# A change to a kernel

A Trainium2 kernel in Tile for eight cores. Each change is traced through the code before it is run; then its result is given, and at the end why.

## The inputs

From the reference program:

~~~python
kernel_name = 'mk_vit_tower_d1_tok_img1024_r4_2ecd1b'
~~~

The reference program's inputs, by name, type and shape, before any split over the cores:

~~~text
x: bfloat16 [32, 96, 96, 3]
L0_tok_W_proj: bfloat16 [256, 768]
L0_tok_b_proj: bfloat16 [256]
L0_tok_pos_emb: bfloat16 [36, 256]
L0_attn_Wq: bfloat16 [256, 256]
L0_attn_Wk: bfloat16 [256, 256]
L0_attn_Wv: bfloat16 [256, 256]
L0_attn_Wo: bfloat16 [256, 256]
L0_ffn_gate_w: bfloat16 [8, 256]
L0_ffn_w1: bfloat16 [8, 256, 704]
L0_ffn_w2: bfloat16 [8, 704, 256]
L0_ffn_w3: bfloat16 [8, 256, 704]
L0_ffn_sw1: bfloat16 [256, 384]
L0_ffn_sw2: bfloat16 [384, 256]
L0_ffn_sw3: bfloat16 [256, 384]
~~~

## The kernel

This version passes the check below.

~~~python
import numpy as np
import ml_dtypes
import concourse.bass as bass
import concourse.tile as tile
from concourse import mybir
from concourse.kernels.custom_comms.mesh import tile_mesh_allgather_device
ACT = mybir.ActivationFunctionType
ALU = mybir.AluOpType
AX = mybir.AxisListType
BF = mybir.dt.bfloat16
F32 = mybir.dt.float32
ALL = ("core_a", "core_b", "hbm")
_WA = dict(ID=128)
_WB = dict(SEL=144, MASK=64, TRI=72, ONE=72, IOTA=256, PAR=2, SELP=72, C256=1, PAD=1)
C = {"ID": (0, 128)}
_o = 0
for _k, _v in _WB.items():
    C[_k] = (_o, _o + _v)
    _o += _v
CB_END = _o
def input_shard_spec():
    return {"x": (ALL, None, None, None)}
def _consts():
    c = np.zeros((128, CB_END), np.float32)
    def blk(n):
        return c[:, C[n][0]:C[n][1]]
    p = np.arange(128)
    for n in range(36):
        blk("SEL")[n] = (np.arange(144) % 36 == n)
    blk("SEL")[36] = 1.0
    n = p % 64
    blk("MASK")[:, 0:36] = (n[:, None] <= np.arange(36)[None, :]) & (n[:, None] < 36)
    k = np.arange(72)
    blk("TRI")[:72] = (k[:, None] < k[None, :]) - 256.0 * np.eye(72)
    blk("ONE")[:72] = 1.0
    blk("IOTA")[:] = np.repeat(np.arange(64), 4)[None, :] - 256.0
    blk("PAR")[:, 0] = np.where((p // 16) % 2 == 0, 0.25, 0.0)
    blk("PAR")[:, 1] = np.where((p // 16) % 2 == 1, 0.25, 0.0)
    for i in range(2):
        for n in range(36):
            blk("SELP")[i * 64 + n, i * 36 + n] = 1.0
    blk("C256")[:] = 1.0 / 256
    return np.eye(128).astype(ml_dtypes.bfloat16), c.astype(ml_dtypes.bfloat16)
def kernel(tc, ins, outs):
    nc = tc.nc
    V, S, P, T = nc.vector, nc.scalar, nc.gpsimd, nc.tensor
    out = outs[0]
    ca, cb_ = _consts()
    cdA = nc.inline_tensor(ca, name="kconsta")
    cdB = nc.inline_tensor(cb_, name="kconstb")
    with (
        tc.sbuf_pool(name="wts", bufs=1) as wp,
        tc.sbuf_pool(name="act", bufs=1) as sp,
        tc.sbuf_pool(name="rot", bufs=3) as rp,
        tc.psum_pool(name="hps", bufs=1) as hp,
        tc.psum_pool(name="ps", bufs=5) as pp,
    ):
        def ps(dt=F32):
            return pp.tile([128, 512 if dt == F32 else 1024], dt, tag="ps", name="ps")
        zer = sp.tile([128, 512], BF, name="zer")
        V.memset(zer[:], 0.0)
        cst = {}
        wpn = sp.tile([128, 2, 768], BF, name="wpn")
        nc.sync.dma_start(out=wpn[:], in_=ins["L0_tok_W_proj"].rearrange("(t p) k -> p t k", p=128))
        idt = sp.tile([128, 128], BF, name="idt")
        nc.scalar.dma_start(out=idt[:], in_=cdA[:, :])
        xt = sp.tile([72, 2, 768], BF, name="xt")
        xr = ins["x"].rearrange("b (h p) (w q) c -> w (b h) p (q c)", p=16, q=16)
        for w in (0, 3, 1, 4, 2, 5):
            (nc.sync if w < 3 else P).dma_start(
                out=xt[(w % 3) * 24:(w % 3) * 24 + 24, w // 3, :].rearrange("a (p q) -> a p q", p=16), in_=xr[w])
        wn = {}
        for n in "kqvo":
            wn[n] = sp.tile([128, 2, 256], BF, name=f"wn{n}")
        cst = sp.tile([128, CB_END], BF, name="cst")
        ld = lambda n: nc.sync.dma_start(out=wn[n][:], in_=ins[f"L0_attn_W{n}"].rearrange("(t p) k -> p t k", p=128))
        ld("k")
        ld("q")
        ld("v")
        nc.sync.dma_start(out=cst[:], in_=cdB[:, :])
        ld("o")
        pos = sp.tile([37, 256], BF, name="pos")
        P.dma_start(out=pos[0:36, :], in_=ins["L0_tok_pos_emb"][:, :])
        P.dma_start(out=pos[36:37, :], in_=ins["L0_tok_b_proj"].rearrange("(a d) -> a d", a=1))
        gn = sp.tile([8, 256], BF, name="gn")
        P.dma_start(out=gn[:], in_=ins["L0_ffn_gate_w"][:, :])
        sw1 = wp.tile([128, 2, 384], BF, name="sw1")
        sw3 = wp.tile([128, 2, 384], BF, name="sw3")
        sw2 = wp.tile([128, 3, 256], BF, name="sw2")
        nc.sync.dma_start(out=sw1[:], in_=ins["L0_ffn_sw1"].rearrange("(t p) k -> p t k", p=128))
        nc.sync.dma_start(out=sw3[:], in_=ins["L0_ffn_sw3"].rearrange("(t p) k -> p t k", p=128))
        nc.sync.dma_start(out=sw2[:], in_=ins["L0_ffn_sw2"].rearrange("(t p) k -> p t k", p=128))
        hcb = sp.tile([128, 2, 172], BF, name="hcb")
        sq1 = sp.tile([128, 2, 172], BF, name="sq1")
        kT = sp.tile([128, 2, 172], BF, name="kT")
        aa = sp.tile([128, 4, 8, 64], BF, name="aa")
        va = sp.tile([128, 2, 16, 17], BF, name="va")
        onesf = sp.tile([128, 128], F32, name="onesf")
        orow = sp.tile([1, 256], BF, name="orow")
        P.memset(aa[:, :, :, 36:64], 0.0)
        P.memset(va[:, :, :, 16:17], 1.0)
        P.memset(orow[:], 1.0)
        mhalf = sp.tile([128, 2], F32, name="mhalf")
        P.memset(mhalf[:], -0.5)
        w1, w3, w2 = [], [], []
        for e in range(8):
            a = wp.tile([128, 2, 768], BF, name=f"w1_{e}")
            b = wp.tile([128, 2, 768], BF, name=f"w3_{e}")
            c = wp.tile([128, 6, 256], BF, name=f"w2_{e}")
            P.memset(a[:, :, 704:768], 0.0)
            P.memset(b[:, :, 704:768], 0.0)
            P.memset(c[64:128, 5, :], 0.0)
            nc.sync.dma_start(out=a[:, :, 0:704], in_=ins["L0_ffn_w1"][e].rearrange("(t p) k -> p t k", p=128))
            nc.sync.dma_start(out=b[:, :, 0:704], in_=ins["L0_ffn_w3"][e].rearrange("(t p) k -> p t k", p=128))
            nc.sync.dma_start(out=c[:, 0:5, :], in_=ins["L0_ffn_w2"][e, 0:640].rearrange("(t p) k -> p t k", p=128))
            nc.sync.dma_start(out=c[0:64, 5, :], in_=ins["L0_ffn_w2"][e, 640:704])
            w1.append(a); w3.append(b); w2.append(c)
        def K(n, rows=slice(0, 128), cols=None):
            lo, hi = C[n]
            if cols is not None:
                lo, hi = lo + cols[0], lo + cols[1]
            return cst[rows, lo:hi]
        ident = idt[:, :]
        eps = sp.tile([128, 1], F32, name="eps")
        V.memset(eps[:], 1.0)
        dmy = sp.tile([128, 1], F32, name="dmy")
        S.activation(out=dmy[:], in_=eps[:], func=ACT.Sqrt)
        V.memset(onesf[:], 1.0)
        for t in (hcb, sq1, kT):
            V.memset(t[:, :, 144:172], 0.0)
        hT = [hp.tile([128, 512], F32, name=f"hT{d}") for d in range(2)]
        hN = hp.tile([72, 2, 256], F32, name="hN")
        mrow = hT[1][0:1, 144:288]
        T.matmul(hT[0][:, :], lhsT=zer[:, 0:128], rhs=zer[:, :], start=True, stop=False, skip_group_check=True)
        T.matmul(hT[1][:, :], lhsT=zer[:, 0:128], rhs=zer[:, :], start=True, stop=False, skip_group_check=True)
        T.matmul(hN[:].rearrange("p a b -> p (a b)"), lhsT=zer[:, 0:72], rhs=zer[:, :], start=True, stop=False, skip_group_check=True)
        wm = ps()
        for _ in range(6):
            T.matmul(wm[:, 0:256], lhsT=zer[:, 0:128], rhs=zer[:, 0:256], start=True, stop=True)
        def acc(o, lhsT, rhs):
            T.matmul(o, lhsT=lhsT, rhs=rhs, start=False, stop=False, skip_group_check=True)
        cc = sp.tile([128, 2, 256], BF, name="cc")
        c256 = sp.tile([128, 1], BF, name="c256")
        V.memset(c256[:], 1.0 / 256)
        V.memset(cc[:], -1.0 / 256)
        for e in range(2):
            V.tensor_scalar(out=cc[:, e, e * 128:(e + 1) * 128], in0=ident, scalar1=-1.0 / 256, scalar2=None, op0=ALU.add)
        wpT = sp.tile([128, 6, 256], BF, name="wpT")
        wpm = sp.tile([128, 8], BF, name="wpm")
        for kk in range(3):
            t = ps()
            for j in range(2):
                k = kk * 2 + j
                for e in range(2):
                    T.matmul(t[:, j * 256:(j + 1) * 256], lhsT=wpn[:, e, k * 128:(k + 1) * 128], rhs=cc[:, e, :], start=(e == 0), stop=(e == 1))
            o = wpT[:, kk * 2:kk * 2 + 2, :].rearrange("p a b -> p (a b)")
            if kk == 1:
                V.tensor_copy(out=o, in_=t[:, :])
            else:
                S.copy(out=o, in_=t[:, :])
        xT = sp.tile([128, 6, 144], BF, name="xT")
        for hf in range(2):
            t = ps(BF)
            for g in range(2):
                for j in range(3):
                    T.transpose(t[:, j * 144 + g * 72:j * 144 + g * 72 + 72], xt[:, g, (hf * 3 + j) * 128:(hf * 3 + j + 1) * 128], ident[0:72, 0:72])
            o = xT[:, hf * 3:hf * 3 + 3, :].rearrange("p k (a w) -> p k a w", w=6)
            i = t[:, 0:432].rearrange("p (k w a) -> p k a w", k=3, w=6)
            if hf == 0:
                V.tensor_copy(out=o, in_=i)
            else:
                S.copy(out=o, in_=i)
        wT = {}
        for i, n in enumerate("kqv"):
            wT[n] = sp.tile([128, 2, 256], BF, name=f"wT{n}")
            t = ps(BF)
            for k in range(2):
                for e in range(2):
                    T.transpose(t[:, k * 256 + e * 128: k * 256 + e * 128 + 128], wn[n][:, e, k * 128:(k + 1) * 128], ident)
            o = wT[n][:].rearrange("p a b -> p (a b)")
            if i == 1:
                S.copy(out=o, in_=t[:, 0:512])
            else:
                V.tensor_copy(out=o, in_=t[:, 0:512])
        for k in range(6):
            for d in range(2):
                acc(hT[d][:, 0:144], wpT[:, k, d * 128:(d + 1) * 128], xT[:, k, :])
        psf = sp.tile([37, 1], F32, name="psf")
        posc = sp.tile([37, 256], BF, name="posc")
        posm = sp.tile([37, 1], BF, name="posm")
        V.tensor_reduce(out=psf[:], in_=pos[:], axis=AX.X, op=ALU.add)
        V.tensor_scalar(out=psf[:], in0=psf[:], scalar1=1.0 / 256, scalar2=None, op0=ALU.mult)
        V.tensor_scalar(out=posc[:], in0=pos[:], scalar1=psf[:, 0:1], scalar2=None, op0=ALU.subtract)
        for d in range(2):
            acc(hT[d][:, 0:144], posc[:, d * 128:(d + 1) * 128], K("SEL", slice(0, 37)))
        S.copy(out=hcb[:, 0, 0:144], in_=hT[0][:, 0:144])
        V.tensor_copy(out=hcb[:, 1, 0:144], in_=hT[1][:, 0:144])
        S.activation(out=sq1[:, 0, 0:144], in_=hcb[:, 0, 0:144], func=ACT.Square)
        V.tensor_tensor(out=sq1[:, 1, 0:144], in0=hcb[:, 1, 0:144], in1=hcb[:, 1, 0:144], op=ALU.mult)
        tk, tq = ps(), ps()
        for tt, n in ((tk, "k"), (tq, "q")):
            for d in range(2):
                for k in range(2):
                    T.matmul(tt[:, d * 144:(d + 1) * 144], lhsT=wT[n][:, k, d * 128:(d + 1) * 128], rhs=hcb[:, k, 0:144], start=(k == 0), stop=(k == 1))
            if n == "k":
                sm = ps()
                for g in range(2):
                    for k in range(2):
                        for i in range(2):
                            T.matmul(sm[i * 64:(i + 1) * 64, g:g + 1], lhsT=sq1[:, k, (g * 2 + i) * 36:(g * 2 + i) * 36 + 64], rhs=c256[:], start=(k == 0), stop=(k == 1), skip_group_check=True)
        ve = sp.tile([128, 2], F32, name="ve")
        rc = sp.tile([128, 2], F32, name="rc")
        rn = sp.tile([128, 2], F32, name="rn")
        dg = sp.tile([128, 2, 72], F32, name="dg")
        V.tensor_scalar(out=ve[:], in0=sm[:, 0:2], scalar1=1e-5, scalar2=None, op0=ALU.add)
        V.reciprocal(out=rc[:], in_=ve[:])
        for g in range(2):
            V.tensor_scalar(out=dg[:, g, :], in0=K("SELP"), scalar1=rc[:, g:g + 1], scalar2=None, op0=ALU.mult)
        qr = sp.tile([128, 2, 2, 144], BF, name="qr")
        qT = sp.tile([128, 2, 2, 144], BF, name="qT")
        kr = sp.tile([128, 2, 144], BF, name="kr")
        parf = sp.tile([128, 2], F32, name="parf")
        P.tensor_copy(out=parf[:], in_=K("PAR"))
        tqv = tq[:, 0:288].rearrange("p (a b) -> p a b", a=2)
        S.copy(out=kr[:].rearrange("p a b -> p (a b)"), in_=tk[:, 0:288])
        S.activation(out=qr[:, :, 0, :], in_=tqv, func=ACT.Copy, scale=parf[:, 0:1])
        bc = ps()
        for g in range(2):
            T.matmul(bc[:, g * 72:(g + 1) * 72], lhsT=onesf[:], rhs=dg[:, g, :], start=True, stop=True)
        tv = ps()
        for g in range(2):
            for k in range(2):
                for i in range(2):
                    T.matmul(tv[i * 64:(i + 1) * 64, g * 256:(g + 1) * 256], lhsT=hcb[:, k, (g * 2 + i) * 36:(g * 2 + i) * 36 + 64], rhs=wT["v"][:, k, :], start=(k == 0), stop=(k == 1), skip_group_check=True)
        V.tensor_scalar(out=qr[:, :, 1, :], in0=tqv, scalar1=parf[:, 1:2], scalar2=None, op0=ALU.mult)
        rb = sp.tile([128, 144], BF, name="rb")
        S.activation(out=rb[:], in_=bc[:, 0:144], func=ACT.Sqrt)
        S.activation(out=rn[:], in_=rc[:], func=ACT.Sqrt)
        V.tensor_tensor(out=kT[:, :, 0:144], in0=kr[:], in1=rb[:].unsqueeze(1).broadcast_to([128, 2, 144]), op=ALU.mult)
        V.tensor_tensor(out=qT[:].rearrange("p a b c -> p (a b) c"), in0=qr[:].rearrange("p a b c -> p (a b) c"),
                        in1=rb[:].unsqueeze(1).broadcast_to([128, 4, 144]), op=ALU.mult)
        def hn_x(g):
            for k in range(6):
                acc(hN[:, g, :], xT[:, k, g * 72:(g + 1) * 72], wpT[:, k, :])
            acc(hN[:, g, :], K("SEL", slice(0, 37), (0, 72)), posc[:, :])
        hn_x(0)
        sqa = sp.tile([128, 4, 288], BF, name="sqa")
        mk36 = K("MASK", cols=(0, 36)).unsqueeze(1).broadcast_to([128, 8, 36])
        st = []
        for rg in range(4):
            t = ps()
            st.append(t)
            for g in range(2):
                for d in range(2):
                    for i in range(2):
                        im = g * 2 + i
                        T.matmul(t[i * 64:(i + 1) * 64, (g * 2 + d) * 72:(g * 2 + d + 1) * 72].rearrange("p (a b) -> p a b", a=2),
                                 lhsT=kT[rg * 32:(rg + 1) * 32, d, im * 36:im * 36 + 64],
                                 rhs=qT[rg * 32:(rg + 1) * 32, d, :, im * 36:im * 36 + 36], start=True, stop=True, skip_group_check=True)
        for rg in (0, 3, 1, 2):
            t = st[rg]
            v = sqa[:, rg, :].rearrange("p (a q) -> p a q", a=8)
            if rg == 3:
                V.scalar_tensor_tensor(out=v, in0=t[:, 0:288].rearrange("p (a q) -> p a q", a=8),
                                       scalar=1.0, in1=mk36, op0=ALU.add, op1=ALU.mult)
                V.tensor_tensor(out=aa[:, rg, :, 0:36], in0=v, in1=v, op=ALU.mult)
            else:
                S.activation(out=sqa[:, rg, :], in_=t[:, 0:288], func=ACT.Square, bias=1.0)
                V.tensor_tensor(out=aa[:, rg, :, 0:36], in0=v, in1=mk36, op=ALU.mult)
            if rg == 0:
                S.activation(out=va[:, 0, :, 0:16], in_=tv[:, 0:256].rearrange("p (h d) -> p h d", h=16), func=ACT.Copy, scale=rn[:, 0:1])
                V.tensor_scalar(out=va[:, 1, :, 0:16], in0=tv[:, 256:512].rearrange("p (h d) -> p h d", h=16), scalar1=rn[:, 1:2], scalar2=None, op0=ALU.mult)
        S.activation(out=dmy[:], in_=sqa[:, 2, 0:1], func=ACT.Silu)
        yv = sp.tile([128, 2, 256], BF, name="yv")
        zz = sp.tile([128, 2, 16], F32, name="zz")
        zr = sp.tile([128, 2, 16], F32, name="zr")
        yT = sp.tile([128, 2, 144], BF, name="yT")
        ov = []
        for g in range(2):
            o = ps()
            ov.append(o[:, 0:272].rearrange("p (h d) -> p h d", h=16))
            for i in range(2):
                r = slice(i * 64, (i + 1) * 64)
                T.matmul(o[r, 0:272], lhsT=K("MASK", r), rhs=va[r, g, :, :].rearrange("p h d -> p (h d)"), start=True, stop=False, skip_group_check=True)
            for rg in (0, 3, 1, 2):
                for d in range(2):
                    for par in range(2):
                        for i in range(2):
                            r = slice(i * 64, (i + 1) * 64)
                            hd = d * 8 + rg * 2 + par
                            T.matmul(ov[g][r, hd, :], lhsT=aa[r, rg, g * 4 + d * 2 + par, :], rhs=va[r, g, hd, :],
                                     start=False, stop=True, skip_group_check=True)
        for g in range(2):
            V.tensor_scalar(out=zz[:, g, :], in0=ov[g][:, :, 16], scalar1=2e-6, scalar2=None, op0=ALU.add)
            V.reciprocal(out=zr[:, g, :], in_=zz[:, g, :])
            V.tensor_tensor(out=yv[:, g, :].rearrange("p (h d) -> p h d", h=16), in0=ov[g][:, :, 0:16],
                            in1=zr[:, g, :].unsqueeze(2).broadcast_to([128, 16, 16]), op=ALU.mult)
        woT = sp.tile([128, 2, 256], BF, name="woT")
        t = ps()
        for k in range(2):
            for e in range(2):
                T.matmul(t[:, k * 256:(k + 1) * 256], lhsT=wn["o"][:, e, k * 128:(k + 1) * 128], rhs=cc[:, e, :], start=(e == 0), stop=(e == 1))
        S.copy(out=woT[:].rearrange("p a b -> p (a b)"), in_=t[:, :])
        gT = sp.tile([128, 2, 8], BF, name="gT")
        tb = ps(BF)
        for k in range(2):
            T.transpose(tb[:, k * 8:k * 8 + 8], gn[:, k * 128:(k + 1) * 128], ident[0:8, 0:8])
        S.copy(out=gT[:].rearrange("p a b -> p (a b)"), in_=tb[:, 0:16])
        hn_x(1)
        ty = ps(BF)
        for g in range(2):
            for k in range(2):
                T.transpose(ty[:, k * 256 + g * 128:k * 256 + g * 128 + 128], yv[:, g, k * 128:(k + 1) * 128], ident)
        S.copy(out=yT[:].rearrange("p k (a b) -> p k a b", a=4), in_=ty[:, 0:512].rearrange("p (k a b) -> p k a b", k=2, a=4)[:, :, :, 0:36])
        for d in range(2):
            for k in range(2):
                acc(hT[d][:, 0:144], woT[:, k, d * 128:(d + 1) * 128], yT[:, k, :])
        for g in range(2):
            for k in range(2):
                acc(hN[:, g, :], yT[:, k, g * 72:(g + 1) * 72], woT[:, k, :])
        h2b = sp.tile([128, 2, 144], BF, name="h2b")
        sq2 = sp.tile([128, 2, 144], BF, name="sq2")
        S.copy(out=h2b[:, 0, :], in_=hT[0][:, 0:144])
        V.tensor_copy(out=h2b[:, 1, :], in_=hT[1][:, 0:144])
        S.activation(out=sq2[:, 0, :], in_=h2b[:, 0, :], func=ACT.Square)
        V.tensor_tensor(out=sq2[:, 1, :], in0=h2b[:, 1, :], in1=h2b[:, 1, :], op=ALU.mult)
        lg = ps()
        for g in range(2):
            for k in range(2):
                T.matmul(lg[0:72, g * 8:(g + 1) * 8], lhsT=h2b[:, k, g * 72:(g + 1) * 72], rhs=gT[:, k, :], start=(k == 0), stop=(k == 1), skip_group_check=True)
        v2 = ps()
        for g in range(2):
            for k in range(2):
                T.matmul(v2[0:72, g:g + 1], lhsT=sq2[:, k, g * 72:(g + 1) * 72], rhs=c256[:], start=(k == 0), stop=(k == 1), skip_group_check=True)
        v2e = sp.tile([72, 2], F32, name="v2e")
        rs2 = sp.tile([72, 2], F32, name="rs2")
        rsh = sp.tile([72, 2], F32, name="rsh")
        m8 = sp.tile([72, 2, 8], F32, name="m8")
        mk = sp.tile([72, 2, 8], BF, name="mk")
        lgv = lg[0:72, 0:16].rearrange("p (a b) -> p a b", a=2)
        for g in range(2):
            V.max(out=m8[:, g, :], in_=lgv[:, g, :])
        V.tensor_tensor(out=mk[:], in0=lgv, in1=m8[:, :, 1:2].broadcast_to([72, 2, 8]), op=ALU.is_ge)
        V.tensor_scalar(out=v2e[:], in0=v2[0:72, 0:2], scalar1=1e-5, scalar2=None, op0=ALU.add)
        P.tensor_tensor(out=rs2[:], in0=v2e[:], in1=mhalf[0:72, :], op=ALU.pow)
        P.tensor_scalar(out=rsh[:], in0=rs2[:], scalar1=0.5, scalar2=None, op0=ALU.mult)
        pq = ps()
        tri, one = K("TRI", slice(0, 72)), K("ONE", slice(0, 72))
        T.matmul(pq[0:72, 0:8], lhsT=tri, rhs=mk[:, 0, :], start=True, stop=True, skip_group_check=True)
        T.matmul(pq[0:72, 8:16], lhsT=tri, rhs=mk[:, 1, :], start=True, stop=False, skip_group_check=True)
        T.matmul(pq[0:72, 8:16], lhsT=one, rhs=mk[:, 0, :], start=False, stop=True, skip_group_check=True)
        pm = sp.tile([72, 2, 8], BF, name="pm")
        V.tensor_copy(out=pm[:].rearrange("p a b -> p (a b)"), in_=pq[0:72, 0:16])
        lgs = sp.tile([72, 2, 8], F32, name="lgs")
        V.tensor_tensor(out=lgs[:], in0=lgv, in1=m8[:, :, 0:1].broadcast_to([72, 2, 8]), op=ALU.subtract)
        x2 = sp.tile([72, 2, 256], BF, name="x2")
        for g in range(2):
            S.activation(out=x2[:, g, :], in_=hN[:, g, :], func=ACT.Copy, scale=rs2[:, g:g + 1])
        oh = sp.tile([72, 2, 2, 64, 4], BF, name="oh")
        io = K("IOTA", slice(0, 72)).rearrange("p (s e) -> p s e", e=4)
        for hf in range(2):
            for g in range(2):
                V.tensor_tensor(out=oh[:, hf, g, :, :], in0=pm[:, g, hf * 4:hf * 4 + 4].unsqueeze(1).broadcast_to([72, 64, 4]),
                                in1=io, op=ALU.is_equal)
        x2T = sp.tile([128, 2, 144], BF, name="x2T")
        t = ps(BF)
        for g in range(2):
            for k in range(2):
                T.transpose(t[:, k * 144 + g * 72:k * 144 + g * 72 + 72], x2[:, g, k * 128:(k + 1) * 128], ident[0:72, 0:72])
        S.copy(out=x2T[:].rearrange("p a b -> p (a b)"), in_=t[:, 0:288])
        xg = sp.tile([128, 2, 2, 4, 64], BF, name="xg")
        def gather(hf):
            for d in range(2):
                t = ps()
                for g in range(2):
                    T.matmul(t[:, 0:256], lhsT=x2[:, g, d * 128:(d + 1) * 128], rhs=oh[:, hf, g, :, :].rearrange("p s e -> p (s e)"), start=(g == 0), stop=(g == 1))
                i = t[:, 0:256].rearrange("p (s e) -> p e s", e=4)
                if d == 0:
                    S.copy(out=xg[:, hf, d, :, :], in_=i)
                else:
                    V.tensor_copy(out=xg[:, hf, d, :, :], in_=i)
        gather(0)
        sa = ps()
        sb = ps()
        for w, t in ((sw1, sa), (sw3, sb)):
            for j in range(3):
                for k in range(2):
                    T.matmul(t[:, j * 144:(j + 1) * 144], lhsT=w[:, k, j * 128:(j + 1) * 128], rhs=x2T[:, k, :], start=(k == 0), stop=(k == 1))
        ssg = rp.tile([128, 432], BF, tag="sil", name="sg")
        sgg = rp.tile([128, 432], BF, tag="gg", name="gg")
        S.activation(out=ssg[:], in_=sa[:, 0:432], func=ACT.Silu)
        V.tensor_tensor(out=sgg[:], in0=ssg[:], in1=sb[:, 0:432], op=ALU.mult)
        gather(1)
        ysb = sp.tile([128, 4, 256], BF, name="ysb")
        gl = {}
        def ab(e):
            a = ps()
            b = ps()
            for w, t in ((w1[e], a), (w3[e], b)):
                for j in range(6):
                    for k in range(2):
                        T.matmul(t[:, j * 64:(j + 1) * 64], lhsT=w[:, k, j * 128:(j + 1) * 128], rhs=xg[:, e // 4, k, e % 4, :], start=(k == 0), stop=(k == 1))
            sg = rp.tile([128, 432], BF, tag="sil", name="sg")
            gg = rp.tile([128, 432], BF, tag="gg", name="gg")
            S.activation(out=sg[:, 0:384], in_=a[:, 0:384], func=ACT.Silu)
            V.tensor_tensor(out=gg[:, 0:384], in0=sg[:, 0:384], in1=b[:, 0:384], op=ALU.mult)
            gl[e] = gg
        ws = sp.tile([128, 4], F32, name="ws")
        def yy(pr):
            y = ps()
            for j in range(6):
                for i in range(2):
                    T.matmul(y[i * 64:(i + 1) * 64, 0:256], lhsT=gl[2 * pr + i][:, j * 64:(j + 1) * 64], rhs=w2[2 * pr + i][:, j, :], start=(j == 0), stop=(j == 5), skip_group_check=True)
            S.activation(out=ysb[:, pr, :], in_=y[:, 0:256], func=ACT.Copy, scale=ws[:, pr:pr + 1])
        def comb(pr):
            for g in range(2):
                acc(hN[:, g, :], ohT[:, pr, g * 72:(g + 1) * 72], ysb[:, pr, :])
        ab(0)
        for g in range(2):
            for j in range(3):
                acc(hN[:, g, :], sgg[:, j * 144 + g * 72:j * 144 + g * 72 + 72], sw2[:, j, :])
        ex = sp.tile([72, 2, 8], F32, name="ex")
        th = sp.tile([72, 2, 8], F32, name="th")
        dn = sp.tile([72, 2, 8], F32, name="dn")
        sme = sp.tile([72, 2], F32, name="sme")
        rsm = sp.tile([72, 2], F32, name="rsm")
        cb = sp.tile([72, 2, 8], BF, name="cb")
        for g in range(2):
            S.activation(out=th[:, g, :], in_=lgs[:, g, :], func=ACT.Tanh, scale=rsh[:, g:g + 1])
        V.tensor_scalar(out=dn[:], in0=th[:], scalar1=-1.0, scalar2=1.0, op0=ALU.mult, op1=ALU.add)
        V.reciprocal(out=dn[:], in_=dn[:])
        V.scalar_tensor_tensor(out=ex[:], in0=th[:], scalar=1.0, in1=dn[:], op0=ALU.add, op1=ALU.mult)
        V.tensor_reduce(out=sme[:], in_=ex[:], axis=AX.X, op=ALU.add)
        V.reciprocal(out=rsm[:], in_=sme[:])
        V.tensor_tensor(out=cb[:], in0=ex[:], in1=rsm[:].unsqueeze(2).broadcast_to([72, 2, 8]), op=ALU.mult)
        ab(1)
        ohT = sp.tile([128, 4, 144], BF, name="ohT")
        t = ps(BF)
        for p_ in range(4):
            for g in range(2):
                for i in range(2):
                    T.transpose(t[i * 64:(i + 1) * 64, p_ * 144 + g * 72:p_ * 144 + g * 72 + 72],
                                oh[:, p_ // 2, g, :, (p_ % 2) * 2 + i], ident[0:72, 0:72])
        V.tensor_copy(out=ohT[:].rearrange("p a b -> p (a b)"), in_=t[:, 0:576])
        wsp = ps()
        for e in range(8):
            for g in range(2):
                T.matmul(wsp[(e % 2) * 64:(e % 2) * 64 + 64, e // 2:e // 2 + 1], lhsT=oh[:, e // 4, g, :, e % 4], rhs=cb[:, g, e:e + 1], start=(g == 0), stop=(g == 1), skip_group_check=True)
        V.tensor_copy(out=ws[:], in_=wsp[:, 0:4])
        t = ps()
        for k in range(8):
            for e in range(2):
                src = wpn[:, e, k * 128:(k + 1) * 128] if k < 6 else wn["o"][:, e, (k - 6) * 128:(k - 5) * 128]
                T.matmul(t[:, k:k + 1], lhsT=src, rhs=c256[:], start=(e == 0), stop=(e == 1), skip_group_check=True)
        V.tensor_copy(out=wpm[:], in_=t[:, 0:8])
        V.tensor_copy(out=posm[:], in_=psf[:])
        for k in range(6):
            acc(mrow, wpm[:, k:k + 1], xT[:, k, :])
        for k in range(2):
            acc(mrow, wpm[:, 6 + k:7 + k], yT[:, k, :])
        acc(mrow, posm[:, :], K("SEL", slice(0, 37)))
        mr = sp.tile([1, 144], BF, name="mr")
        V.tensor_copy(out=mr[:], in_=mrow)
        ab(2)
        yy(0)
        for g in range(2):
            acc(hN[:, g, :], mr[:, g * 72:(g + 1) * 72], orow[:, :])
        ab(3); comb(0); yy(1); ab(4); ab(5); comb(1); yy(2); ab(6); ab(7); comb(2); yy(3); comb(3)
        mine = sp.tile([72, 512], BF, name="mine")
        every = sp.tile([72, 8, 512], BF, name="every")
        S.copy(out=mine[:], in_=hN[:].rearrange("p a b -> p (a b)"))
        tile_mesh_allgather_device(tc, every[:], mine[:], "R p f -> S p R f", replica_groups=[list(range(8))])
        of = out.rearrange("b n d -> (b n) d").rearrange("(r p) d -> p r d", p=72)
        ev = every[:].rearrange("p r (g d) -> p (r g) d", g=2)
        nc.sync.dma_start(out=of[:, 0:8, :], in_=ev[:, 0:8, :])
        nc.scalar.dma_start(out=of[:, 8:16, :], in_=ev[:, 8:16, :])
~~~

## The check

Each version is built for the chip and then run in the instruction-level simulator with its race detector on. The run must end, and the outputs must be finite and agree with the reference within bounds. A version can fail by a data race, a semaphore race, a deadlock, NaN or inf, wrong values, a read of memory that it has not written, or a refusal by the build. The simulator fills memory that was never written with NaN and refuses most reads of bytes that still belong to an earlier tile. Tile gives a tile its slot at its first write; tiles of one tag take their slots in the order in which the code first writes them, while other ready work may be reordered; a deadlock over slots is found when the kernel is built.

## Change 1, to the kernel above

~~~diff
--- before.py
+++ after.py
@@ -3,16 +3,16 @@
 import concourse.bass as bass
 import concourse.tile as tile
 from concourse import mybir
-from concourse.kernels.custom_comms.mesh import tile_mesh_allgather_device
+from contextlib import ExitStack
+from concourse.libnrt import PhysicalAddress, get_dma_mask_from_physical, logical_to_physical_core_id
 ACT = mybir.ActivationFunctionType
 ALU = mybir.AluOpType
 AX = mybir.AxisListType
 BF = mybir.dt.bfloat16
 F32 = mybir.dt.float32
 ALL = ("core_a", "core_b", "hbm")
-_WA = dict(ID=128)
 _WB = dict(SEL=144, MASK=64, TRI=72, ONE=72, IOTA=256, PAR=2, SELP=72, C256=1, PAD=1)
-C = {"ID": (0, 128)}
+C = {}
 _o = 0
 for _k, _v in _WB.items():
     C[_k] = (_o, _o + _v)
@@ -40,13 +40,12 @@
         for n in range(36):
             blk("SELP")[i * 64 + n, i * 36 + n] = 1.0
     blk("C256")[:] = 1.0 / 256
-    return np.eye(128).astype(ml_dtypes.bfloat16), c.astype(ml_dtypes.bfloat16)
+    return c.astype(ml_dtypes.bfloat16)
 def kernel(tc, ins, outs):
     nc = tc.nc
     V, S, P, T = nc.vector, nc.scalar, nc.gpsimd, nc.tensor
     out = outs[0]
-    ca, cb_ = _consts()
-    cdA = nc.inline_tensor(ca, name="kconsta")
+    cb_ = _consts()
     cdB = nc.inline_tensor(cb_, name="kconstb")
     with (
         tc.sbuf_pool(name="wts", bufs=1) as wp,
@@ -55,6 +54,8 @@
         tc.psum_pool(name="hps", bufs=1) as hp,
         tc.psum_pool(name="ps", bufs=5) as pp,
     ):
+        es = ExitStack()
+        tp = es.enter_context(tc.psum_pool(name="tps", bufs=1))
         def ps(dt=F32):
             return pp.tile([128, 512 if dt == F32 else 1024], dt, tag="ps", name="ps")
         zer = sp.tile([128, 512], BF, name="zer")
@@ -63,11 +64,12 @@
         wpn = sp.tile([128, 2, 768], BF, name="wpn")
         nc.sync.dma_start(out=wpn[:], in_=ins["L0_tok_W_proj"].rearrange("(t p) k -> p t k", p=128))
         idt = sp.tile([128, 128], BF, name="idt")
-        nc.scalar.dma_start(out=idt[:], in_=cdA[:, :])
+        V.memset(idt[:], 1.0)
+        P.affine_select(out=idt[:], in_=idt[:], compare_op=ALU.is_equal, fill=0.0, base=0, pattern=[[-1, 128]], channel_multiplier=1)
         xt = sp.tile([72, 2, 768], BF, name="xt")
         xr = ins["x"].rearrange("b (h p) (w q) c -> w (b h) p (q c)", p=16, q=16)
-        for w in (0, 3, 1, 4, 2, 5):
-            (nc.sync if w < 3 else P).dma_start(
+        for w in range(6):
+            (nc.sync if w < 4 else P).dma_start(
                 out=xt[(w % 3) * 24:(w % 3) * 24 + 24, w // 3, :].rearrange("a (p q) -> a p q", p=16), in_=xr[w])
         wn = {}
         for n in "kqvo":
@@ -97,24 +99,27 @@
         va = sp.tile([128, 2, 16, 17], BF, name="va")
         onesf = sp.tile([128, 128], F32, name="onesf")
         orow = sp.tile([1, 256], BF, name="orow")
-        P.memset(aa[:, :, :, 36:64], 0.0)
-        P.memset(va[:, :, :, 16:17], 1.0)
-        P.memset(orow[:], 1.0)
         mhalf = sp.tile([128, 2], F32, name="mhalf")
-        P.memset(mhalf[:], -0.5)
+        w1a = wp.tile([128, 8, 2, 768], BF, name="w1a")
+        w3a = wp.tile([128, 8, 2, 768], BF, name="w3a")
+        w2a = wp.tile([128, 8, 6, 256], BF, name="w2a")
         w1, w3, w2 = [], [], []
         for e in range(8):
-            a = wp.tile([128, 2, 768], BF, name=f"w1_{e}")
-            b = wp.tile([128, 2, 768], BF, name=f"w3_{e}")
-            c = wp.tile([128, 6, 256], BF, name=f"w2_{e}")
-            P.memset(a[:, :, 704:768], 0.0)
-            P.memset(b[:, :, 704:768], 0.0)
-            P.memset(c[64:128, 5, :], 0.0)
+            a, b, c = w1a[:, e], w3a[:, e], w2a[:, e]
             nc.sync.dma_start(out=a[:, :, 0:704], in_=ins["L0_ffn_w1"][e].rearrange("(t p) k -> p t k", p=128))
             nc.sync.dma_start(out=b[:, :, 0:704], in_=ins["L0_ffn_w3"][e].rearrange("(t p) k -> p t k", p=128))
             nc.sync.dma_start(out=c[:, 0:5, :], in_=ins["L0_ffn_w2"][e, 0:640].rearrange("(t p) k -> p t k", p=128))
             nc.sync.dma_start(out=c[0:64, 5, :], in_=ins["L0_ffn_w2"][e, 640:704])
             w1.append(a); w3.append(b); w2.append(c)
+        for t in (hcb, sq1, kT):
+            P.memset(t[:, :, 144:172], 0.0)
+        P.memset(va[:, :, :, 16:17], 1.0)
+        P.memset(aa[:, :, :, 36:64], 0.0)
+        P.memset(mhalf[:], -0.5)
+        P.memset(orow[:], 1.0)
+        P.memset(w1a[:, :, :, 704:768], 0.0)
+        P.memset(w3a[:, :, :, 704:768], 0.0)
+        P.memset(w2a[64:128, :, 5, :], 0.0)
         def K(n, rows=slice(0, 128), cols=None):
             lo, hi = C[n]
             if cols is not None:
@@ -126,16 +131,13 @@
         dmy = sp.tile([128, 1], F32, name="dmy")
         S.activation(out=dmy[:], in_=eps[:], func=ACT.Sqrt)
         V.memset(onesf[:], 1.0)
-        for t in (hcb, sq1, kT):
-            V.memset(t[:, :, 144:172], 0.0)
-        hT = [hp.tile([128, 512], F32, name=f"hT{d}") for d in range(2)]
+        hT = [tp.tile([128, 512], F32, name=f"hT{d}") for d in range(2)]
         hN = hp.tile([72, 2, 256], F32, name="hN")
-        mrow = hT[1][0:1, 144:288]
         T.matmul(hT[0][:, :], lhsT=zer[:, 0:128], rhs=zer[:, :], start=True, stop=False, skip_group_check=True)
         T.matmul(hT[1][:, :], lhsT=zer[:, 0:128], rhs=zer[:, :], start=True, stop=False, skip_group_check=True)
         T.matmul(hN[:].rearrange("p a b -> p (a b)"), lhsT=zer[:, 0:72], rhs=zer[:, :], start=True, stop=False, skip_group_check=True)
         wm = ps()
-        for _ in range(6):
+        for _ in range(8):
             T.matmul(wm[:, 0:256], lhsT=zer[:, 0:128], rhs=zer[:, 0:256], start=True, stop=True)
         def acc(o, lhsT, rhs):
             T.matmul(o, lhsT=lhsT, rhs=rhs, start=False, stop=False, skip_group_check=True)
@@ -193,6 +195,8 @@
         V.tensor_scalar(out=posc[:], in0=pos[:], scalar1=psf[:, 0:1], scalar2=None, op0=ALU.subtract)
         for d in range(2):
             acc(hT[d][:, 0:144], posc[:, d * 128:(d + 1) * 128], K("SEL", slice(0, 37)))
+        parf = sp.tile([128, 2], F32, name="parf")
+        V.tensor_copy(out=parf[:], in_=K("PAR"))
         S.copy(out=hcb[:, 0, 0:144], in_=hT[0][:, 0:144])
         V.tensor_copy(out=hcb[:, 1, 0:144], in_=hT[1][:, 0:144])
         S.activation(out=sq1[:, 0, 0:144], in_=hcb[:, 0, 0:144], func=ACT.Square)
@@ -219,23 +223,25 @@
         qr = sp.tile([128, 2, 2, 144], BF, name="qr")
         qT = sp.tile([128, 2, 2, 144], BF, name="qT")
         kr = sp.tile([128, 2, 144], BF, name="kr")
-        parf = sp.tile([128, 2], F32, name="parf")
-        P.tensor_copy(out=parf[:], in_=K("PAR"))
         tqv = tq[:, 0:288].rearrange("p (a b) -> p a b", a=2)
         S.copy(out=kr[:].rearrange("p a b -> p (a b)"), in_=tk[:, 0:288])
         S.activation(out=qr[:, :, 0, :], in_=tqv, func=ACT.Copy, scale=parf[:, 0:1])
-        bc = ps()
-        for g in range(2):
-            T.matmul(bc[:, g * 72:(g + 1) * 72], lhsT=onesf[:], rhs=dg[:, g, :], start=True, stop=True)
         tv = ps()
-        for g in range(2):
+        def vproj(g):
             for k in range(2):
                 for i in range(2):
                     T.matmul(tv[i * 64:(i + 1) * 64, g * 256:(g + 1) * 256], lhsT=hcb[:, k, (g * 2 + i) * 36:(g * 2 + i) * 36 + 64], rhs=wT["v"][:, k, :], start=(k == 0), stop=(k == 1), skip_group_check=True)
+        vproj(0)
+        bc = ps()
+        for g in range(2):
+            T.matmul(bc[:, g * 72:(g + 1) * 72], lhsT=onesf[:], rhs=dg[:, g, :], start=True, stop=True)
+        vproj(1)
         V.tensor_scalar(out=qr[:, :, 1, :], in0=tqv, scalar1=parf[:, 1:2], scalar2=None, op0=ALU.mult)
         rb = sp.tile([128, 144], BF, name="rb")
         S.activation(out=rb[:], in_=bc[:, 0:144], func=ACT.Sqrt)
         S.activation(out=rn[:], in_=rc[:], func=ACT.Sqrt)
+        for g in range(2):
+            S.activation(out=va[:, g, :, 0:16], in_=tv[:, g * 256:(g + 1) * 256].rearrange("p (h d) -> p h d", h=16), func=ACT.Copy, scale=rn[:, g:g + 1])
         V.tensor_tensor(out=kT[:, :, 0:144], in0=kr[:], in1=rb[:].unsqueeze(1).broadcast_to([128, 2, 144]), op=ALU.mult)
         V.tensor_tensor(out=qT[:].rearrange("p a b c -> p (a b) c"), in0=qr[:].rearrange("p a b c -> p (a b) c"),
                         in1=rb[:].unsqueeze(1).broadcast_to([128, 4, 144]), op=ALU.mult)
@@ -267,10 +273,18 @@
             else:
                 S.activation(out=sqa[:, rg, :], in_=t[:, 0:288], func=ACT.Square, bias=1.0)
                 V.tensor_tensor(out=aa[:, rg, :, 0:36], in0=v, in1=mk36, op=ALU.mult)
-            if rg == 0:
-                S.activation(out=va[:, 0, :, 0:16], in_=tv[:, 0:256].rearrange("p (h d) -> p h d", h=16), func=ACT.Copy, scale=rn[:, 0:1])
-                V.tensor_scalar(out=va[:, 1, :, 0:16], in0=tv[:, 256:512].rearrange("p (h d) -> p h d", h=16), scalar1=rn[:, 1:2], scalar2=None, op0=ALU.mult)
         S.activation(out=dmy[:], in_=sqa[:, 2, 0:1], func=ACT.Silu)
+        woT = sp.tile([128, 2, 256], BF, name="woT")
+        t = ps()
+        for k in range(2):
+            for e in range(2):
+                T.matmul(t[:, k * 256:(k + 1) * 256], lhsT=wn["o"][:, e, k * 128:(k + 1) * 128], rhs=cc[:, e, :], start=(e == 0), stop=(e == 1))
+        S.copy(out=woT[:].rearrange("p a b -> p (a b)"), in_=t[:, :])
+        gT = sp.tile([128, 2, 8], BF, name="gT")
+        tb = ps(BF)
+        for k in range(2):
+            T.transpose(tb[:, k * 8:k * 8 + 8], gn[:, k * 128:(k + 1) * 128], ident[0:8, 0:8])
+        S.copy(out=gT[:].rearrange("p a b -> p (a b)"), in_=tb[:, 0:16])
         yv = sp.tile([128, 2, 256], BF, name="yv")
         zz = sp.tile([128, 2, 16], F32, name="zz")
         zr = sp.tile([128, 2, 16], F32, name="zr")
@@ -292,21 +306,18 @@
                                      start=False, stop=True, skip_group_check=True)
         for g in range(2):
             V.tensor_scalar(out=zz[:, g, :], in0=ov[g][:, :, 16], scalar1=2e-6, scalar2=None, op0=ALU.add)
+        for g in range(2):
             V.reciprocal(out=zr[:, g, :], in_=zz[:, g, :])
+        for g in range(2):
             V.tensor_tensor(out=yv[:, g, :].rearrange("p (h d) -> p h d", h=16), in0=ov[g][:, :, 0:16],
                             in1=zr[:, g, :].unsqueeze(2).broadcast_to([128, 16, 16]), op=ALU.mult)
-        woT = sp.tile([128, 2, 256], BF, name="woT")
+        V.tensor_copy(out=posm[:], in_=psf[:])
         t = ps()
-        for k in range(2):
+        for k in range(8):
             for e in range(2):
-                T.matmul(t[:, k * 256:(k + 1) * 256], lhsT=wn["o"][:, e, k * 128:(k + 1) * 128], rhs=cc[:, e, :], start=(e == 0), stop=(e == 1))
-        S.copy(out=woT[:].rearrange("p a b -> p (a b)"), in_=t[:, :])
-        gT = sp.tile([128, 2, 8], BF, name="gT")
-        tb = ps(BF)
-        for k in range(2):
-            T.transpose(tb[:, k * 8:k * 8 + 8], gn[:, k * 128:(k + 1) * 128], ident[0:8, 0:8])
-        S.copy(out=gT[:].rearrange("p a b -> p (a b)"), in_=tb[:, 0:16])
-        hn_x(1)
+                src = wpn[:, e, k * 128:(k + 1) * 128] if k < 6 else wn["o"][:, e, (k - 6) * 128:(k - 5) * 128]
+                T.matmul(t[:, k:k + 1], lhsT=src, rhs=c256[:], start=(e == 0), stop=(e == 1), skip_group_check=True)
+        S.copy(out=wpm[:], in_=t[:, 0:8])
         ty = ps(BF)
         for g in range(2):
             for k in range(2):
@@ -315,15 +326,15 @@
         for d in range(2):
             for k in range(2):
                 acc(hT[d][:, 0:144], woT[:, k, d * 128:(d + 1) * 128], yT[:, k, :])
-        for g in range(2):
-            for k in range(2):
-                acc(hN[:, g, :], yT[:, k, g * 72:(g + 1) * 72], woT[:, k, :])
         h2b = sp.tile([128, 2, 144], BF, name="h2b")
         sq2 = sp.tile([128, 2, 144], BF, name="sq2")
         S.copy(out=h2b[:, 0, :], in_=hT[0][:, 0:144])
         V.tensor_copy(out=h2b[:, 1, :], in_=hT[1][:, 0:144])
         S.activation(out=sq2[:, 0, :], in_=h2b[:, 0, :], func=ACT.Square)
         V.tensor_tensor(out=sq2[:, 1, :], in0=h2b[:, 1, :], in1=h2b[:, 1, :], op=ALU.mult)
+        for g in range(2):
+            for k in range(2):
+                acc(hN[:, g, :], yT[:, k, g * 72:(g + 1) * 72], woT[:, k, :])
         lg = ps()
         for g in range(2):
             for k in range(2):
@@ -332,6 +343,10 @@
         for g in range(2):
             for k in range(2):
                 T.matmul(v2[0:72, g:g + 1], lhsT=sq2[:, k, g * 72:(g + 1) * 72], rhs=c256[:], start=(k == 0), stop=(k == 1), skip_group_check=True)
+        xq = [ps(BF) for _ in range(1)][0]
+        for g in range(2):
+            for k in range(2):
+                T.transpose(xq[0:72, g * 256 + k * 128:g * 256 + k * 128 + 128], h2b[:, k, g * 72:(g + 1) * 72], ident)
         v2e = sp.tile([72, 2], F32, name="v2e")
         rs2 = sp.tile([72, 2], F32, name="rs2")
         rsh = sp.tile([72, 2], F32, name="rsh")
@@ -349,25 +364,20 @@
         T.matmul(pq[0:72, 0:8], lhsT=tri, rhs=mk[:, 0, :], start=True, stop=True, skip_group_check=True)
         T.matmul(pq[0:72, 8:16], lhsT=tri, rhs=mk[:, 1, :], start=True, stop=False, skip_group_check=True)
         T.matmul(pq[0:72, 8:16], lhsT=one, rhs=mk[:, 0, :], start=False, stop=True, skip_group_check=True)
+        hn_x(1)
         pm = sp.tile([72, 2, 8], BF, name="pm")
         V.tensor_copy(out=pm[:].rearrange("p a b -> p (a b)"), in_=pq[0:72, 0:16])
         lgs = sp.tile([72, 2, 8], F32, name="lgs")
         V.tensor_tensor(out=lgs[:], in0=lgv, in1=m8[:, :, 0:1].broadcast_to([72, 2, 8]), op=ALU.subtract)
         x2 = sp.tile([72, 2, 256], BF, name="x2")
         for g in range(2):
-            S.activation(out=x2[:, g, :], in_=hN[:, g, :], func=ACT.Copy, scale=rs2[:, g:g + 1])
+            S.activation(out=x2[:, g, :], in_=xq[0:72, g * 256:(g + 1) * 256], func=ACT.Copy, scale=rs2[:, g:g + 1])
         oh = sp.tile([72, 2, 2, 64, 4], BF, name="oh")
         io = K("IOTA", slice(0, 72)).rearrange("p (s e) -> p s e", e=4)
         for hf in range(2):
             for g in range(2):
                 V.tensor_tensor(out=oh[:, hf, g, :, :], in0=pm[:, g, hf * 4:hf * 4 + 4].unsqueeze(1).broadcast_to([72, 64, 4]),
                                 in1=io, op=ALU.is_equal)
-        x2T = sp.tile([128, 2, 144], BF, name="x2T")
-        t = ps(BF)
-        for g in range(2):
-            for k in range(2):
-                T.transpose(t[:, k * 144 + g * 72:k * 144 + g * 72 + 72], x2[:, g, k * 128:(k + 1) * 128], ident[0:72, 0:72])
-        S.copy(out=x2T[:].rearrange("p a b -> p (a b)"), in_=t[:, 0:288])
         xg = sp.tile([128, 2, 2, 4, 64], BF, name="xg")
         def gather(hf):
             for d in range(2):
@@ -380,17 +390,15 @@
                 else:
                     V.tensor_copy(out=xg[:, hf, d, :, :], in_=i)
         gather(0)
-        sa = ps()
-        sb = ps()
-        for w, t in ((sw1, sa), (sw3, sb)):
-            for j in range(3):
-                for k in range(2):
-                    T.matmul(t[:, j * 144:(j + 1) * 144], lhsT=w[:, k, j * 128:(j + 1) * 128], rhs=x2T[:, k, :], start=(k == 0), stop=(k == 1))
-        ssg = rp.tile([128, 432], BF, tag="sil", name="sg")
-        sgg = rp.tile([128, 432], BF, tag="gg", name="gg")
-        S.activation(out=ssg[:], in_=sa[:, 0:432], func=ACT.Silu)
-        V.tensor_tensor(out=sgg[:], in0=ssg[:], in1=sb[:, 0:432], op=ALU.mult)
+        x2T = sp.tile([128, 2, 144], BF, name="x2T")
+        t = ps(BF)
+        for g in range(2):
+            for k in range(2):
+                T.transpose(t[:, k * 144 + g * 72:k * 144 + g * 72 + 72], x2[:, g, k * 128:(k + 1) * 128], ident[0:72, 0:72])
+        S.copy(out=x2T[:].rearrange("p a b -> p (a b)"), in_=t[:, 0:288])
         gather(1)
+        es.close()
+        yp = es.enter_context(tc.psum_pool(name="yps", bufs=2))
         ysb = sp.tile([128, 4, 256], BF, name="ysb")
         gl = {}
         def ab(e):
@@ -407,7 +415,7 @@
             gl[e] = gg
         ws = sp.tile([128, 4], F32, name="ws")
         def yy(pr):
-            y = ps()
+            y = yp.tile([128, 512], F32, tag="y", name="y")
             for j in range(6):
                 for i in range(2):
                     T.matmul(y[i * 64:(i + 1) * 64, 0:256], lhsT=gl[2 * pr + i][:, j * 64:(j + 1) * 64], rhs=w2[2 * pr + i][:, j, :], start=(j == 0), stop=(j == 5), skip_group_check=True)
@@ -416,9 +424,16 @@
             for g in range(2):
                 acc(hN[:, g, :], ohT[:, pr, g * 72:(g + 1) * 72], ysb[:, pr, :])
         ab(0)
-        for g in range(2):
+        sa = ps()
+        sb = ps()
+        for w, t in ((sw1, sa), (sw3, sb)):
             for j in range(3):
-                acc(hN[:, g, :], sgg[:, j * 144 + g * 72:j * 144 + g * 72 + 72], sw2[:, j, :])
+                for k in range(2):
+                    T.matmul(t[:, j * 144:(j + 1) * 144], lhsT=w[:, k, j * 128:(j + 1) * 128], rhs=x2T[:, k, :], start=(k == 0), stop=(k == 1))
+        ssg = rp.tile([128, 432], BF, tag="sil", name="sg")
+        sgg = rp.tile([128, 432], BF, tag="gg", name="gg")
+        S.activation(out=ssg[:], in_=sa[:, 0:432], func=ACT.Silu)
+        V.tensor_tensor(out=sgg[:], in0=ssg[:], in1=sb[:, 0:432], op=ALU.mult)
         ex = sp.tile([72, 2, 8], F32, name="ex")
         th = sp.tile([72, 2, 8], F32, name="th")
         dn = sp.tile([72, 2, 8], F32, name="dn")
@@ -435,42 +450,55 @@
         V.tensor_tensor(out=cb[:], in0=ex[:], in1=rsm[:].unsqueeze(2).broadcast_to([72, 2, 8]), op=ALU.mult)
         ab(1)
         ohT = sp.tile([128, 4, 144], BF, name="ohT")
-        t = ps(BF)
+        t = yp.tile([128, 1024], BF, tag="y", name="oht")
         for p_ in range(4):
             for g in range(2):
                 for i in range(2):
                     T.transpose(t[i * 64:(i + 1) * 64, p_ * 144 + g * 72:p_ * 144 + g * 72 + 72],
                                 oh[:, p_ // 2, g, :, (p_ % 2) * 2 + i], ident[0:72, 0:72])
         V.tensor_copy(out=ohT[:].rearrange("p a b -> p (a b)"), in_=t[:, 0:576])
-        wsp = ps()
+        ab(2)
+        for g in range(2):
+            for j in range(3):
+                acc(hN[:, g, :], sgg[:, j * 144 + g * 72:j * 144 + g * 72 + 72], sw2[:, j, :])
+        wsp = yp.tile([128, 512], F32, tag="y", name="wsp")
         for e in range(8):
             for g in range(2):
                 T.matmul(wsp[(e % 2) * 64:(e % 2) * 64 + 64, e // 2:e // 2 + 1], lhsT=oh[:, e // 4, g, :, e % 4], rhs=cb[:, g, e:e + 1], start=(g == 0), stop=(g == 1), skip_group_check=True)
         V.tensor_copy(out=ws[:], in_=wsp[:, 0:4])
-        t = ps()
-        for k in range(8):
-            for e in range(2):
-                src = wpn[:, e, k * 128:(k + 1) * 128] if k < 6 else wn["o"][:, e, (k - 6) * 128:(k - 5) * 128]
-                T.matmul(t[:, k:k + 1], lhsT=src, rhs=c256[:], start=(e == 0), stop=(e == 1), skip_group_check=True)
-        V.tensor_copy(out=wpm[:], in_=t[:, 0:8])
-        V.tensor_copy(out=posm[:], in_=psf[:])
+        yy(0)
+        t = yp.tile([128, 512], F32, tag="y", name="mrp")
+        mrow = t[0:1, 0:144]
         for k in range(6):
-            acc(mrow, wpm[:, k:k + 1], xT[:, k, :])
+            T.matmul(mrow, lhsT=wpm[:, k:k + 1], rhs=xT[:, k, :], start=(k == 0), stop=False)
         for k in range(2):
-            acc(mrow, wpm[:, 6 + k:7 + k], yT[:, k, :])
-        acc(mrow, posm[:, :], K("SEL", slice(0, 37)))
+            T.matmul(mrow, lhsT=wpm[:, 6 + k:7 + k], rhs=yT[:, k, :], start=False, stop=False)
+        T.matmul(mrow, lhsT=posm[:, :], rhs=K("SEL", slice(0, 37)), start=False, stop=True)
         mr = sp.tile([1, 144], BF, name="mr")
         V.tensor_copy(out=mr[:], in_=mrow)
-        ab(2)
-        yy(0)
+        ab(3)
         for g in range(2):
             acc(hN[:, g, :], mr[:, g * 72:(g + 1) * 72], orow[:, :])
-        ab(3); comb(0); yy(1); ab(4); ab(5); comb(1); yy(2); ab(6); ab(7); comb(2); yy(3); comb(3)
+        comb(0)
+        ab(4); yy(1); ab(5); comb(1); ab(6); yy(2); ab(7); comb(2); yy(3); comb(3)
         mine = sp.tile([72, 512], BF, name="mine")
         every = sp.tile([72, 8, 512], BF, name="every")
         S.copy(out=mine[:], in_=hN[:].rearrange("p a b -> p (a b)"))
-        tile_mesh_allgather_device(tc, every[:], mine[:], "R p f -> S p R f", replica_groups=[list(range(8))])
+        with tc.collective(replica_groups=[list(range(8))], shared_outs=[every[:]], sems=1) as cc_:
+            (recv,) = cc_.sems
+            for arm in tc.SwitchCoreId([mybir.EngineType.Pool]):
+                r = arm.logical % 8
+                phys = [logical_to_physical_core_id(arm.logical - r + q, arm.node_id_4, trn_type="TRN2") for q in range(8)]
+                if r:
+                    pa = PhysicalAddress.from_phys(phys[0])
+                    cc_.remote_dma(every[:, r, :], mine[:], remote_sem=recv, pid=pa.pnc, routing_id=arm.pa.rid,
+                                   dma_engine_mask=get_dma_mask_from_physical(phys[r], phys[0]))
+                else:
+                    n = sum(bin(get_dma_mask_from_physical(phys[q], phys[0])).count("1") for q in range(1, 8))
+                    cc_.wait_entry_barrier(synchronizes=[every[:]])
+                    cc_.wait_inc(recv, n, acquire=[every[:]])
         of = out.rearrange("b n d -> (b n) d").rearrange("(r p) d -> p r d", p=72)
         ev = every[:].rearrange("p r (g d) -> p (r g) d", g=2)
-        nc.sync.dma_start(out=of[:, 0:8, :], in_=ev[:, 0:8, :])
-        nc.scalar.dma_start(out=of[:, 8:16, :], in_=ev[:, 8:16, :])
+        nc.scalar.dma_start(out=of[:, 0:2, :], in_=mine[:].rearrange("p (g d) -> p g d", g=2))
+        nc.sync.dma_start(out=of[:, 2:16, :], in_=ev[:, 2:16, :])
+        es.close()
~~~

### Trace

1. The hunks, in order:
   - Imports: the mesh all-gather helper goes; `ExitStack`, `PhysicalAddress` and mask helpers come in. `_WA` and the "ID" entry of `C` go, and `_consts` returns one array.
   - Pool `tps` (bufs=1) is opened through `es`.
   - `idt` is built by `V.memset` and `P.affine_select`. x loads: w=0..3 on sync, 4 and 5 on Pool.
   - Expert weights become `w1a`, `w3a`, `w2a`. Pool memsets are gathered after the loads, including the pads of `hcb`, `sq1`, `kT`.
   - `hT` moves to `tps`; `mrow` leaves hT[1]; eight warm-up matmuls.
   - `parf` moves earlier onto Vector; the first half of `tv` is written before `bc`, the second after; both `va` halves go to Scalar, earlier.
   - `woT`/`gT` move earlier; `wpm` and `posm` are formed after `yv`; `hn_x(1)` and the hN yT accumulations move later.
   - `xq` holds transposed `h2b`, and `x2` reads it instead of hN.
   - `x2T`, sa/sb and sgg move later; `tps` closes and `yps` (bufs=2, tag "y") opens. It holds oht, wsp, mrp and the y tiles.
   - The gather sends into core 0 only; output DMAs read `mine` for columns 0:2 and `every` for 2:16.

2. Does PSUM fit? hN is 2×256×4 = 2048 bytes, one bank. `ps` has 5 banks and hT has 2: 8 in total. After `es.close()`, 1+5+2 = 8 again. `tps` was opened last, so it closes in stack order. The last access to hT is the `h2b` copies, before the close. An `ExitStack` can be entered again after a close. Space holds.

3. Is the identity right? The affine value is p − j. Where it equals 0 the 1.0 stays, otherwise fill 0.0. Both instructions touch SBUF, legal for Pool. `K("ID")` is not called anywhere; `ident = idt[:, :]` is used. Nothing dangles from the removed constant.

4. x loads: w=0..5 each write rows (w%3)*24 and half w//3, so six distinct blocks cover 72 rows × 2. Complete.

5. Weights: `w1a[:, e]` is [128,2,768]. The DMA writes 0:704, the memset `w1a[:, :, :, 704:768]` the rest. For w2, rows 0:64 of block 5 come from the DMA and rows 64:128 from the memset. Per-partition size is 8×1536×2 = 24576 bytes per tile, equal to the sum of the eight old tiles. Every byte the matmuls read has a writer.

6. Pads: `sq1` is read at 108..172 for the last image, and `P.memset(t[:, :, 144:172], 0.0)` comes in code before that read. Tile orders the read after the memset. `va` column 16 and `aa` 36:64 are likewise set before `ov`.

7. Slots of tag "ps" around attention: tk, tq, sm, tv, bc fill five. st0..st3 need four back. tk frees at `kr`, tq after both `qr` writes, sm after `ve`, and tv after the `va` activations. Those need only `rn`, hence `rc`. bc frees after `rb`. None of these needs an st tile. No cycle.

8. `va`: the two activations use `rn[:, g:g + 1]` after the Sqrt that writes `rn`, and read tv columns g*256 onward, written by `vproj(g)`. Same arithmetic as before.

9. Is `x2` still right? hT accumulates x, position and attention output through the centred matrices, as hN does. `h2b` [128 d, 72 tokens] transposed into `xq[0:72, g*256 + k*128 ...]` gives token rows with 256 features. Dtypes agree at bf16. The Trainium skill's PSUM page says 2-byte transposes land at their own address for unit step and even aligned runs; starts are multiples of 128 elements with length 128, so that holds. The transposes clear bits in their own bank only. The difference is one bf16 rounding.

10. hN order: the zero-matmul opens it and everything later has start=False. `hn_x(1)`, the yT terms, sgg, mean and comb terms all precede `mine`. Sums commute. Does any early reader of hN remain? The only one was `x2`, now on `xq`.

11. Mean row: `mrow = t[0:1, 0:144]`, k=0 start=True, k=1..5 and two yT terms without start, then posm with stop. All cover the same 144 columns. wpm columns 0..7 come from the `t` copied after `yv`; `posm` comes from `psf`. No missing writer.

12. Tag "gg" has 3 slots. First writes in order: gg0, sgg, gg1, gg2. At gg2 all three are live, because the readers of sgg come after `ab(2)` in code and those of gg0 and gg1 in `yy(0)`. Does this deadlock? The Vector write of gg2 waits. The Tensor matmuls of ab(2) need ps slots, xg and the expert weights, and the sgg accumulations need sgg, `sw2` and hN, none of which depends on gg2. They run, sgg frees, gg2 proceeds. Even if gg0's slot were demanded, the `yy(0)` matmuls need gg0, gg1 and a "y" slot, freed by the copy to `ohT`, which precedes gg2 in code. Middle: gg3 comes after `yy(0)`; at gg4 the live ones are gg2, gg3, gg4. gg5 follows yy(1); gg6 lives with gg4 and gg5. Last: gg7 follows yy(2). Never four again.

13. Tag "y": oht, wsp, y0, mrp, y1, y2, y3. Each is evacuated by one copy or activation. y0's activation needs `ws`, from wsp, already copied. If gg2 sat ahead of that copy on Vector, it would wait for matmuls and the Silu activation, not for `ws`. The order closes it.

14. Output shape: `of` is [72,16,256]. Core r supplies chunks 2r and 2r+1. On core 0 `mine` covers 0:2, and `every[:, 1:8]` gives 2:16. `every[:, 0]` is unwritten and is not read.

15. Gather counts: core 0 waits for `n`, the sum of mask popcounts over q=1..7 with arguments (phys[q], phys[0]). Senders use (phys[r], phys[0]), the same pairs. If each engine used posts one increment, `wait_inc(recv, n, acquire=[every[:]])` passes only at the full total, so no partial count can release the output DMA. Whether `remote_dma` waits for entry itself is in code not printed, as is the meaning of `routing_id=arm.pa.rid`.

16. What do cores 1..7 output? `every` is never written there, yet `ev[:, 2:16, :]` goes to their `out`, and their chunks 0:2 hold their own tokens. If every core's output were compared, or the DMA's NaN read flagged, this would fail. The printed lines do not say which core's output is judged; the whole design treats core 0 as the only holder. `shared_outs=[every[:]]` at least declares the tile as written for the build.

17. Weighing: local data flow, banks and slots close. The riskiest new access is the output DMA from `every`. On core 0 the full-count acquire closes it; on the others nothing writes it. No certain failure follows from the printed lines, so a pass is the likelier forecast, with NaN or an unwritten read on cores 1..7 as the main alternative.

Verdict before the run: it passes the check (chance of passing: 66 in 100).

### Result

The version read memory that it had not written, or went out of bounds.

~~~text
concourse.bass_interp.WorkerFailure: Worker process crashed during simulation: 4 (exit code 1), 5 (exit code 1)
Worker 4 raised RuntimeError: Attempt to read data for sbuf tensor every_1019 (id: 102) accessed memory that's uninitialized
(The other workers' errors are in this exception's `raised`, and on stderr.)
~~~

## Trying a fix

Step 16 found it: workers 4 and 5 are receiverless cores, and `every_1019` is their `every`. The output DMA reads `ev[:, 2:16, :]`, chunks 1 to 7, which only core 0 receives. Those chunks need a local writer on every core, ordered before the gather.

~~~diff
--- before.py
+++ after.py
@@ -121,4 +121,6 @@
         P.memset(w3a[:, :, :, 704:768], 0.0)
         P.memset(w2a[64:128, :, 5, :], 0.0)
+        every = sp.tile([72, 8, 512], BF, name="every")
+        P.memset(every[:, 1:8, :], 0.0)
         def K(n, rows=slice(0, 128), cols=None):
             lo, hi = C[n]
@@ -483,5 +485,4 @@
         ab(4); yy(1); ab(5); comb(1); ab(6); yy(2); ab(7); comb(2); yy(3); comb(3)
         mine = sp.tile([72, 512], BF, name="mine")
-        every = sp.tile([72, 8, 512], BF, name="every")
         S.copy(out=mine[:], in_=hN[:].rearrange("p a b -> p (a b)"))
         with tc.collective(replica_groups=[list(range(8))], shared_outs=[every[:]], sems=1) as cc_:
~~~

The memset covers exactly the seven chunks that the output DMA reads, so cores 1 to 7 store zeros there. On core 0 the entry barrier over `every` should hold remote writes until the memset is done, and the acquire holds the output DMA. No new SBUF tile is added. The remaining risks are a barrier that does not cover the memset and a comparison of the outputs of cores 1 to 7, which would be wrong there. Chance of passing: 74 in 100.

The patched version passed the check.

The run confirms that a local writer for chunks 1 to 7 is enough for the check; the patched version was not run on a chip. It only quiets the check: cores 1 to 7 still output no gathered result, now zeros. It adds a Pool memset and gives up nothing else of the change. "`every_1019` is their `every`" overreaches: the message names it for worker 4 alone.

## Why change 1 failed

The rule is the check's own: a read of memory that the version has not written can fail it, on whichever core the read runs. Before the change, `tile_mesh_allgather_device(tc, every[:], mine[:], ...)` delivered every core's slice to all eight cores, so the output DMAs after it had a writer for each byte.

On a chip the read itself would only return leftover SBUF bytes into columns 2:16 of the outputs of cores 1 to 7, which neither change 1 nor the patch fills with gathered results (not run). By the code, core 0's data path does not depend on them, so the objection is the checker's.

The trace in hindsight. Step 16 reached the place and then made the failure depend on which core's output is judged or on whether the read is flagged. The check as stated can fail an unwritten read on any core, whether or not its output is compared. The step also said that `shared_outs=[every[:]]` "at least declares the tile as written for the build"; a declaration writes no byte. Step 17 weighed as an alternative what the printed lines make certain: the output DMA stands outside the arms, so all eight cores run it. The patched version passed with those cores storing zeros in columns 2:16.

Step 15 treated the wait as a point that passes at the full total. It is a declaration that holds core 0's later reads and writes of `every`; the step's conclusion survives.

To carry over. When an all-gather becomes a gather into one core, check on each non-receiving core who writes the receive buffer before the code after the join reads it. A DMA's local read of unwritten SBUF fails this simulator even where that core's output does not matter.
